# A change to a kernel

A Trainium2 kernel in Tile for eight cores. Each change is traced through the code before it is run; then its result is given, and at the end why.

## The inputs

From the reference program:

~~~python
kernel_name = 'mk_cond_resid_d2_seqx_r2_4a87ed'
_drawn_inputs = setup_float32
def setup_float32(seed: int=0):
    np.random.seed(seed)
    _w = jnp.asarray
    def _rec_inputs():
        import jax
        import jax.numpy as jnp
        _rk = jax.random.key(0)
        x = -0.000125 + 0.9999 * jax.random.normal(jax.random.fold_in(_rk, 1), (4, 1024, 512), jnp.float32)
        _lenS = 1024 - jax.random.randint(jax.random.fold_in(_rk, 7), (4,), 0, max(1, 1024 // 4) + 1, jnp.int32)
        _lenS2 = 1024 - jax.random.randint(jax.random.fold_in(_rk, 8), (4,), 0, max(1, 1024 // 4) + 1, jnp.int32)
        cond_1024 = 0.00513981 + 1.0024 * jax.random.normal(jax.random.fold_in(_rk, 11), (4, 512), jnp.float32)
        return (x, cond_1024)
    x, cond_1024 = _rec_inputs()
    def _L0_cond_setup():
        import jax, jax.numpy as jnp
        import numpy as np
        IN_FEATURES = 512
        OUT_FEATURES = 512
        BATCH = 32
        SEQ = 512
        EPS = 1e-08
        key = jax.random.key(0)
        k1, k2, k3 = jax.random.split(key, 3)
        Efou = jax.random.normal(k1, (BATCH, SEQ, IN_FEATURES), dtype=jnp.float32)
        y = jax.random.normal(k2, (BATCH, IN_FEATURES), dtype=jnp.float32)
        weight = jax.random.normal(k3, (IN_FEATURES, OUT_FEATURES), dtype=jnp.float32)
        return {'Efou': Efou, 'y': y, 'weight': weight}
    _L0_cond_all = _L0_cond_setup()
    _L0_cond_in = {k: v for k, v in _L0_cond_all.items() if k in ('weight',)}
    del _L0_cond_all
    def _L1_cond_setup():
        import jax, jax.numpy as jnp
        import numpy as np
        D, HS, HE, E, K = (512, 1024, 512, 8, 2)
        B, T = (4, 512)
        N_SHARED = 1
        key = jax.random.key(0)
        ks = jax.random.split(key, 9)
        g = lambda k, shape, s: jax.random.normal(k, shape, jnp.float32) * s
        return {'x': g(ks[0], (B, T, D), 1.0), 't_emb': g(ks[1], (B, D), 1.0), 'router_W': g(ks[2], (2 * D, E), 0.01), 'router_bias': jnp.zeros((E,), jnp.float32), 'w1': g(ks[3], (D, HS), 0.02), 'w3': g(ks[4], (D, HS), 0.02), 'w2': g(ks[5], (HS, D), 0.02), 'W1e': g(ks[6], (E, D, HE), 0.02), 'W2e': g(ks[7], (E, HE, D), 0.02)}
    _L1_cond_all = _L1_cond_setup()
    _L1_cond_in = {k: v for k, v in _L1_cond_all.items() if k in ('router_W', 'router_bias', 'w1', 'w3', 'w2', 'W1e', 'W2e')}
    del _L1_cond_all
    return {'x': x, 'cond_1024': cond_1024, 'L0_cond_weight': _L0_cond_in['weight'], 'L1_cond_router_W': _L1_cond_in['router_W'], 'L1_cond_router_bias': _L1_cond_in['router_bias'], 'L1_cond_w1': _L1_cond_in['w1'], 'L1_cond_w3': _L1_cond_in['w3'], 'L1_cond_w2': _L1_cond_in['w2'], 'L1_cond_W1e': _L1_cond_in['W1e'], 'L1_cond_W2e': _L1_cond_in['W2e']}
def setup_float32(seed=0):
    import zlib
    import numpy as np
    out = dict(_drawn_inputs(seed))
    spreads = {'L1_cond_router_bias': (0.0, 0.769)}
    factors = {'L1_cond_router_W': 19.985}
    for name, (base, spread) in spreads.items():
        noise = np.random.default_rng([zlib.crc32(name.encode()), seed]).standard_normal(out[name].shape)
        drawn = base * np.exp(spread * noise) if base else spread * noise
        out[name] = jnp.asarray(drawn.astype(out[name].dtype))
    for name, factor in factors.items():
        out[name] = (out[name] * factor).astype(out[name].dtype)
    return out
def setup_inputs():
    return {k: jnp.asarray(v).astype(jnp.bfloat16) for k, v in setup_float32(0).items()}
~~~

## The kernel

This version passes the check below.

~~~python
from contextlib import ExitStack
from concourse import bass, mybir
from concourse.libnrt import PhysicalAddress, get_dma_mask_from_physical, logical_to_physical_core_id
BF = mybir.dt.bfloat16
F32 = mybir.dt.float32
U32 = mybir.dt.uint32
I32 = mybir.dt.int32
ALU = mybir.AluOpType
ACTF = mybir.ActivationFunctionType
AX = mybir.AxisListType
T = 512
NT = 4
K = 4
MAXT = 15
BASET = 10
LATE = 7
NP = 8
def input_shard_spec():
    return {
        "x": (("core_a", "core_b"), "hbm", None),
        "cond_1024": (("core_a", "core_b"), None),
    }
def kernel(tc, ins, outs):
    nc = tc.nc
    V = nc.vector
    x, cond = ins["x"], ins["cond_1024"]
    out = outs[0]
    W0d, W1d, W2d = ins["L0_cond_weight"], ins["L1_cond_W1e"], ins["L1_cond_W2e"]
    xd = nc.dram_tensor("x2_rows", [T, 512], BF)
    yd = nc.dram_tensor("y_rows", [2 * T, 512], BF)
    with ExitStack() as es:
        C = es.enter_context(tc.sbuf_pool(name="const", bufs=1))
        W = es.enter_context(tc.sbuf_pool(name="work", bufs=2))
        S4 = es.enter_context(tc.sbuf_pool(name="silu", bufs=6))
        WR = es.enter_context(tc.sbuf_pool(name="w1ring", bufs=4))
        R = es.enter_context(tc.sbuf_pool(name="routed", bufs=3))
        PS = es.enter_context(tc.psum_pool(name="ps", bufs=2))
        PT = es.enter_context(tc.psum_pool(name="pt", bufs=2))
        PH = es.enter_context(tc.psum_pool(name="ph", bufs=2))
        PY = es.enter_context(tc.psum_pool(name="py", bufs=2))
        early = ExitStack()
        E = early.enter_context(tc.sbuf_pool(name="early", bufs=1))
        xn = E.tile([128, NT, 512], BF, name="xn")
        w0 = E.tile([128, K, 512], BF, name="w0")
        c4 = C.tile([4, 128], BF, name="c4")
        def load_w0(eng, j):
            eng.dma_start(out=w0[:, 2 * j:2 * j + 2, :],
                          in_=W0d[256 * j:256 * j + 256, :].rearrange("(k p) c -> p k c", p=128))
        nc.scalar.dma_start(out=c4[:], in_=cond[0, :].rearrange("(k p) -> k p", p=128))
        for j in range(2):
            nc.sync.dma_start(out=xn[:, 2 * j:2 * j + 2, :],
                              in_=x[0, 256 * j:256 * j + 256, :].rearrange("(i p) c -> p i c", p=128))
        load_w0(nc.scalar, 0)
        load_w0(nc.sync, 1)
        rw = C.tile([128, 8, 8], BF, name="rw")
        nc.sync.dma_start(out=rw[:], in_=ins["L1_cond_router_W"].rearrange("(k p) e -> p k e", p=128))
        rb = C.tile([128, 8], BF, name="rb")
        nc.sync.dma_start(out=rb[:], in_=ins["L1_cond_router_bias"][:].unsqueeze(0).to_broadcast([128, 8]))
        w1 = C.tile([128, K, 1024], BF, name="w1")
        w3 = C.tile([128, K, 1024], BF, name="w3")
        for j in range(2):
            c = slice(512 * j, 512 * j + 512)
            nc.sync.dma_start(out=w1[:, :, c], in_=ins["L1_cond_w1"][:, c].rearrange("(k p) c -> p k c", p=128))
            nc.sync.dma_start(out=w3[:, :, c], in_=ins["L1_cond_w3"][:, c].rearrange("(k p) c -> p k c", p=128))
        w2 = C.tile([128, 8, 512], BF, name="w2")
        nc.sync.dma_start(out=w2[:], in_=ins["L1_cond_w2"].rearrange("(k p) c -> p k c", p=128))
        ET = mybir.EngineType
        order = ExitStack()
        order.enter_context(tc.manual_schedule(engines={ET.PE, ET.DVE, ET.Activation, ET.Pool, ET.SP}))
        wz = C.tile([128, 512], BF, name="wz")
        V.memset(wz[:], 0.0)
        ones1 = C.tile([128, 1], BF, name="ones1")
        V.memset(ones1[:], 1.0)
        onesM = C.tile([128, 128], BF, name="onesM")
        V.memset(onesM[:], 1.0)
        mhalf = C.tile([128, K], F32, name="mhalf")
        V.memset(mhalf[:], -0.5)
        ident = C.tile([128, 128], BF, name="ident")
        nc.gpsimd.affine_select(out=ident[:], in_=onesM[:], pattern=[[1, 128]], compare_op=ALU.is_equal,
                                fill=0.0, base=0, channel_multiplier=-1)
        wu = PY.tile([128, 512], F32, name="py")
        for _ in range(6):
            nc.tensor.matmul(wu[:, :], wz[:, 0:128], wz[:, :], start=True, stop=True)
        dummy = C.tile([128, 1], F32, name="dummy")
        nc.scalar.activation(dummy[:], wz[:, 0:1], ACTF.Sigmoid)
        cps = PY.tile([128, K], BF, name="py")
        nc.tensor.transpose(cps[:, :], c4[:, :], ident[:4, :4])
        cT = C.tile([128, K], F32, name="cT")
        V.tensor_copy(cT[:], cps[:, :])
        ys = C.tile([128, K], F32, name="ys")
        V.tensor_scalar(out=ys[:], in0=cT[:], scalar1=float(512.0 ** -0.5), scalar2=None, op0=ALU.mult)
        xT = E.tile([128, K, T], BF, name="xT")
        we = E.tile([128, K, 512], BF, name="we")
        sq = E.tile([128, K, 512], BF, name="sq")
        tps = []
        for k in range(K):
            tp = (PT, PT, PS, PS)[k].tile([128, T], BF, name=("pt", "pt", "ps", "ps")[k])
            for i in range(NT):
                nc.tensor.transpose(tp[:, i * 128:(i + 1) * 128], xn[:, i, k * 128:(k + 1) * 128], ident[:])
            tps.append(tp)
        def make_we(k):
            V.tensor_scalar(out=we[:, k, :], in0=w0[:, k, :], scalar1=ys[:, k:k + 1], scalar2=None, op0=ALU.mult)
        V.tensor_copy(xT[:, 0, :], tps[0][:, :])
        nc.scalar.copy(xT[:, 1, :], tps[1][:, :])
        make_we(0)
        nc.scalar.activation(sq[:, 0, :], w0[:, 0, :], ACTF.Square, scale=ys[:, 0:1])
        V.tensor_copy(xT[:, 2, :], tps[2][:, :])
        nc.scalar.copy(xT[:, 3, :], tps[3][:, :])
        for k in range(1, K):
            make_we(k)
        nc.scalar.activation(sq[:, 2, :], w0[:, 2, :], ACTF.Square, scale=ys[:, 2:3])
        for k in (1, 3):
            V.tensor_tensor(out=sq[:, k, :], in0=we[:, k, :], in1=we[:, k, :], op=ALU.mult)
        cB = C.tile([128, K, 128], BF, name="cB")
        for k in range(K):
            nc.gpsimd.tensor_copy(cB[:, k, :], cT[:, k:k + 1].to_broadcast([128, 128]))
        ps4 = [P.tile([128, T], F32, name=n) for P, n in ((PT, "pt"), (PT, "pt"), (PH, "ph"), (PH, "ph"))]
        vps = PY.tile([128, K], F32, name="py")
        for k in range(K):
            for o in range(K):
                nc.tensor.matmul(ps4[o][:, :], we[:, k, o * 128:(o + 1) * 128], xT[:, k, :], start=k == 0, stop=k == K - 1)
            if k == 1:
                for o in range(K):
                    for j in range(K):
                        nc.tensor.matmul(vps[:, o:o + 1], sq[:, j, o * 128:(o + 1) * 128], ones1[:, :], start=j == 0, stop=j == K - 1)
        ve = C.tile([128, K], F32, name="ve")
        V.tensor_scalar(out=ve[:], in0=vps[:, :], scalar1=1e-8, scalar2=None, op0=ALU.add)
        d = C.tile([128, K], F32, name="d")
        nc.gpsimd.tensor_tensor(out=d[:], in0=ve[:], in1=mhalf[:], op=ALU.pow)
        def iota(name, shape, pattern, base=0, cm=0, dt=F32):
            t = C.tile(shape, dt, name=name)
            nc.gpsimd.iota(t[:], pattern=pattern, base=base, channel_multiplier=cm,
                           allow_small_or_imprecise_dtypes=True)
            return t
        iota8 = iota("iota8", [128, 8], [[1, 8]])
        iotaS = iota("iotaS", [128, 128], [[1, 128]], base=1, dt=BF)
        tneg = iota("tneg", [128, MAXT], [[-128, MAXT]], base=1)
        iotaT = iota("iotaT", [1, MAXT], [[1, MAXT]])
        iota512 = iota("iota512", [128, T], [[1, T]])
        thr = iota("thr", [128, 8, 4], [[0, 8], [128, 4]])
        MV = C.tile([128, NT, MAXT, 6], BF, name="MV")
        for j, step, base, cm in ((0, 0, 0, 1), (1, 128, 0, 0), (2, 0, 0, 0), (3, 0, 0, 1), (4, 128, -2048, 0)):
            nc.gpsimd.iota(MV[:, :, :, j:j + 1], pattern=[[step, NT], [0, MAXT], [0, 1]], base=base,
                           channel_multiplier=cm, allow_small_or_imprecise_dtypes=True)
        off = iota("off", [128, 2], [[2048, 2]])
        tri = C.tile([128, 128], BF, name="tri")
        nc.gpsimd.affine_select(out=tri[:], in_=onesM[:], pattern=[[1, 128]], compare_op=ALU.is_gt,
                                fill=0.0, base=0, channel_multiplier=-1)
        ut = C.tile([128, 8, 8], F32, name="ut")
        nc.gpsimd.memset(ut[:], 1.0)
        nc.gpsimd.affine_select(out=ut[:], in_=ut[:], pattern=[[1, 8], [-1, 8]], compare_op=ALU.is_ge,
                                fill=0.0, base=0, channel_multiplier=0)
        x2T = C.tile([128, K, T], BF, name="x2T")
        g = C.tile([128, 8, T], BF, name="g")
        sh = {}
        def shared_mm(h, w, pool, name, ks=range(K)):
            if (h, w) not in sh:
                sh[h, w] = pool.tile([128, T], F32, name=name)
            wt = w1 if w == 0 else w3
            for k in ks:
                nc.tensor.matmul(sh[h, w][:, :], wt[:, k, h * 128:(h + 1) * 128], x2T[:, k, :], start=k == 0, stop=k == K - 1)
        def shared_sig(h):
            sg = S4.tile([128, T], BF, name="sg")
            h1 = S4.tile([128, T], BF, name="h1")
            h3 = S4.tile([128, T], BF, name="h3")
            nc.scalar.activation(sg[:], sh[h, 0][:, :], ACTF.Sigmoid)
            nc.scalar.copy(h1[:], sh[h, 0][:, :])
            nc.scalar.copy(h3[:], sh[h, 1][:, :])
            def product():
                V.tensor_tensor(out=h1[:], in0=h1[:], in1=sg[:], op=ALU.mult)
                V.tensor_tensor(out=g[:, h, :], in0=h1[:], in1=h3[:], op=ALU.mult)
            return product
        def half(n):
            h, w = divmod(n, 2)
            shared_mm(h, w, PS, "ps")
            if w == 0:
                th = W.tile([128, T], F32, name="th")
                sl = W.tile([128, T], BF, name="slt")
                nc.scalar.activation(th[:], sh[h, 0][:, :], ACTF.Tanh, scale=0.5)
                V.scalar_tensor_tensor(out=sl[:], in0=th[:], scalar=1.0, in1=sh[h, 0][:, :], op0=ALU.add, op1=ALU.mult)
                sh[h, 2] = sl
            else:
                V.scalar_tensor_tensor(out=g[:, h, :], in0=sh[h, 1][:, :], scalar=0.5, in1=sh[h, 2][:], op0=ALU.mult, op1=ALU.mult)
        x2n = C.tile([128, NT, 512], BF, name="x2n")
        lp = PY.tile([128, NT, 8], F32, name="py")
        for i in range(NT):
            for k in range(K):
                nc.tensor.matmul(lp[:, i, :], cB[:, k, :], rw[:, 4 + k, :], start=i == 0 and k == 0, stop=False)
        tpn = {}
        def trans(i, ks=range(K)):
            if i not in tpn:
                tpn[i] = PT.tile([128, 512], BF, name="pt")
            for k in ks:
                nc.tensor.transpose(tpn[i][:, k * 128:(k + 1) * 128], x2T[:, k, i * 128:(i + 1) * 128], ident[:])
        for o in range(K):
            V.scalar_tensor_tensor(out=x2T[:, o, :], in0=ps4[o][:, :], scalar=d[:, o:o + 1], in1=xT[:, o, :],
                                   op0=ALU.mult, op1=ALU.add)
            for i in range(NT):
                nc.tensor.matmul(lp[:, i, :], x2T[:, o, i * 128:(i + 1) * 128], rw[:, o, :], start=False, stop=o == K - 1 and i == NT - 1)
            shared_mm(0, 0, PS, "ps", [o])
            shared_mm(0, 1, PS, "ps", [o])
        s = C.tile([128, NT, 8], F32, name="s")
        nc.scalar.activation(s[:], lp[:, :, :], ACTF.Sigmoid)
        trans(0)
        nc.scalar.copy(x2n[:, 0, :], tpn[0][:, :])
        trans(1)
        nc.scalar.copy(x2n[:, 1, :], tpn[1][:, :])
        shared_mm(1, 0, PH, "ph")
        mul = {0: shared_sig(0)}
        sel = C.tile([128, NT, 8], F32, name="sel")
        V.tensor_tensor(out=sel[:], in0=s[:], in1=rb[:].unsqueeze(1).to_broadcast([128, NT, 8]), op=ALU.add)
        m8 = C.tile([128, NT, 8], F32, name="m8")
        ix = C.tile([128, NT, 8], U32, name="ix")
        for i in range(NT):
            V.max(m8[:, i, :], sel[:, i, :])
        for i in range(NT):
            V.max_index(ix[:, i, :], m8[:, i, :], sel[:, i, :])
        OH = C.tile([128, 2, NT, 8], F32, name="OH")
        V.tensor_tensor(out=OH[:], in0=iota8[:].unsqueeze(1).unsqueeze(1).to_broadcast([128, 2, NT, 8]),
                        in1=ix[:, :, 0:2].rearrange("p i k -> p k i").unsqueeze(3).to_broadcast([128, 2, NT, 8]), op=ALU.is_equal)
        M = C.tile([128, NT, 8], BF, name="M")
        V.tensor_tensor(out=M[:], in0=OH[:, 0], in1=OH[:, 1], op=ALU.add)
        ct = PY.tile([128, 8], F32, name="py")
        rk = PY.tile([128, NT, 8], F32, name="py")
        for i in range(NT):
            nc.tensor.matmul(ct[:, :], onesM[:], M[:, i, :], start=i == 0, stop=i == NT - 1)
        for i in range(NT):
            nc.tensor.matmul(rk[:, i, :], tri[:], M[:, i, :], start=True, stop=i == 0)
            for j in range(i):
                nc.tensor.matmul(rk[:, i, :], onesM[:], M[:, j, :], start=False, stop=j == i - 1)
        trans(2)
        nc.scalar.copy(x2n[:, 2, :], tpn[2][:, :])
        trans(3)
        nc.scalar.copy(x2n[:, 3, :], tpn[3][:, :])
        for j in range(2):
            nc.sync.dma_start(out=xd[j * 256:j * 256 + 256, :].rearrange("(i p) c -> p i c", p=128),
                              in_=x2n[:, 2 * j:2 * j + 2, :])
        shared_mm(1, 1, PH, "ph")
        mul[1] = shared_sig(1)
        nv = C.tile([128, 2, 8], F32, name="nv")
        gt = C.tile([128, 8, 4], F32, name="gt")
        V.tensor_tensor(out=gt[:], in0=ct[:, :].unsqueeze(2).to_broadcast([128, 8, 4]), in1=thr[:], op=ALU.is_gt)
        V.tensor_scalar(out=nv[:, 1, :], in0=ct[:, :], scalar1=0.0, scalar2=None, op0=ALU.is_gt)
        V.reduce_sum(nv[:, 0, :], gt[:], axis=AX.X)
        cq = C.tile([128, 2, 8, 8], F32, name="cq")
        cum = C.tile([128, 2, 8], F32, name="cum")
        V.tensor_tensor(out=cq[:], in0=ut[:].unsqueeze(1).to_broadcast([128, 2, 8, 8]),
                        in1=nv[:].unsqueeze(2).to_broadcast([128, 2, 8, 8]), op=ALU.mult)
        V.reduce_sum(cum[:], cq[:], axis=AX.X)
        regx = C.tile([1, MAXT], I32, name="regx")
        la = C.tile([1, 2, MAXT, 8], F32, name="la")
        regs = C.tile([1, 16], I32, name="regs")
        rege = C.tile([1, 8], I32, name="rege")
        regn = C.tile([1, 2], I32, name="regn")
        le = C.tile([1, 8, 8], F32, name="le")
        V.tensor_tensor(out=le[:], in0=cum[0:1, 1, :].unsqueeze(1).to_broadcast([1, 8, 8]),
                        in1=iota8[0:1, :].unsqueeze(2).to_broadcast([1, 8, 8]), op=ALU.is_le)
        V.tensor_tensor(out=la[:, 0], in0=cum[0:1, 0, :].unsqueeze(1).to_broadcast([1, MAXT, 8]),
                        in1=iotaT[:].unsqueeze(2).to_broadcast([1, MAXT, 8]), op=ALU.is_le)
        excl = C.tile([128, 8], F32, name="excl")
        V.tensor_tensor(out=excl[:], in0=cum[:, 0, :], in1=nv[:, 0, :], op=ALU.subtract)
        lasta = C.tile([1, 1], F32, name="lasta")
        V.tensor_scalar(out=lasta[:], in0=cum[0:1, 1, 7:8], scalar1=-1.0, scalar2=None, op0=ALU.add)
        ea = C.tile([1, 8], F32, name="ea")
        V.reduce_sum(ea[:], le[:], axis=AX.X)
        spos = C.tile([128, NT, 8], F32, name="spos")
        V.scalar_tensor_tensor(out=spos[:], in0=excl[:].unsqueeze(1).to_broadcast([128, NT, 8]), scalar=128.0,
                               in1=rk[:, :, :], op0=ALU.mult, op1=ALU.add)
        V.tensor_scalar(out=rege[:], in0=ea[:], scalar1=7.0, scalar2=None, op0=ALU.min)
        sp2 = C.tile([128, 2, NT, 8], F32, name="sp2")
        V.tensor_tensor(out=sp2[:], in0=OH[:], in1=spos[:].unsqueeze(1).to_broadcast([128, 2, NT, 8]), op=ALU.mult)
        slot = C.tile([128, 2, NT], F32, name="slot")
        V.reduce_sum(slot[:], sp2[:], axis=AX.X)
        V.tensor_tensor(out=la[:, 1], in0=la[:, 0], in1=nv[0:1, 1, :].unsqueeze(1).to_broadcast([1, MAXT, 8]), op=ALU.mult)
        V.tensor_copy(regn[:], cum[0:1, :, 7])
        dp = C.tile([128, 2, NT, MAXT], F32, name="dp")
        V.tensor_tensor(out=dp[:], in0=slot[:].unsqueeze(3).to_broadcast([128, 2, NT, MAXT]),
                        in1=tneg[:].unsqueeze(1).unsqueeze(1).to_broadcast([128, 2, NT, MAXT]), op=ALU.add)
        at = C.tile([1, 2, MAXT], F32, name="at")
        V.reduce_sum(at[:], la[:], axis=AX.X)
        hh = C.tile([128, 2, NT, MAXT], F32, name="hh")
        V.scalar_tensor_tensor(out=hh[:], in0=dp[:], scalar=128.0, in1=dp[:], op0=ALU.is_le, op1=ALU.mult)
        V.tensor_scalar(out=regx[:], in0=at[:, 0], scalar1=7.0, scalar2=None, op0=ALU.min)
        V.tensor_scalar(out=regs[:, 0:MAXT], in0=at[:, 1], scalar1=lasta[:], scalar2=None, op0=ALU.min)
        q = C.tile([128, NT, MAXT], F32, name="q")
        V.tensor_tensor(out=q[:], in0=hh[:, 0], in1=hh[:, 1], op=ALU.max)
        V.tensor_scalar(out=MV[:, :, :, 5], in0=hh[:, 1], scalar1=0.0, scalar2=512.0, op0=ALU.is_gt, op1=ALU.mult)
        early.close()
        G = es.enter_context(tc.sbuf_pool(name="gathered", bufs=BASET))
        L = es.enter_context(tc.sbuf_pool(name="late", bufs=1))
        Ps, ips, idfs, xgs, dsts = {}, {}, {}, {}, {}
        def onehot(t):
            Ps[t] = R.tile([128, NT, 128], BF, name="P")
            for i in range(NT):
                V.tensor_scalar(out=Ps[t][:, i, :], in0=iotaS[:], scalar1=q[:, i, t:t + 1], scalar2=None, op0=ALU.is_equal)
        def inverse(t):
            ips[t] = PY.tile([128, 2, 3], F32, name="py")
            for i in range(NT):
                nc.tensor.matmul(ips[t][:, :, :], Ps[t][:, i, :], MV[:, i, t, :], start=i == 0, stop=i == NT - 1)
        def gather(t):
            idfs[t] = R.tile([128, 2], F32, name="idf")
            V.reduce_sum(idfs[t][:], ips[t][:, :, :], axis=AX.X)
            idx = G.tile([128, 2], I32, name="idx")
            V.tensor_tensor(out=idx[:], in0=idfs[t][:], in1=off[:], op=ALU.add)
            dsts[t] = idx
            xgs[t] = G.tile([128, 512], BF, name="xg")
            nc.gpsimd.indirect_dma_start(xgs[t][:], None, xd[:, :], bass.IndirectOffsetOnAxis(ap=idx[:, :1], axis=0))
        W2s = C.tile([128, 8, K, 512], BF, name="W2s")
        nact, W1t, puts, ylate, spread, zputs, lputs, dstl = [], {}, [], {}, {}, [], {}, {}
        bound = 2 * T - 1
        def behind(reg, t):
            ra = R.tile([1, 1], I32, name="ra")
            V.scalar_tensor_tensor(out=ra[:], in0=idfs[t][0:1, 0:1], scalar=0.0, in1=reg, op0=ALU.mult, op1=ALU.add)
            return ra[:]
        def fetch(dst, dram, src, **kw):
            ev = nc.sync.value_load(src, min_val=0, max_val=7)
            nc.sync.dma_start(out=dst, in_=dram[bass.ds(ev, 1)].rearrange("o (k p) c -> p (o k) c", p=128), **kw)
        def load_w1(t, after=None):
            W1t[t] = WR.tile([128, K, 512], BF, name="W1t")
            src = rege[0:1, 0:1] if t == 0 else regx[0:1, t:t + 1]
            fetch(W1t[t][:], W1d, src if after is None else behind(src, after))
        def load_w2(a, after=None):
            if a and not nact:
                nact.append(nc.sync.value_load(regn[0:1, 1:2]))
            src = rege[0:1, a:a + 1]
            fetch(W2s[:, a], W2d, src if after is None else behind(src, after), **({"cond": nact[0] > a} if a else {}))
        st = {}
        def transposed(src, name):
            tp = PT.tile([128, K, 128], BF, name="pt")
            for k in range(K):
                nc.tensor.transpose(tp[:, k, :], src[:, k * 128:(k + 1) * 128], ident[:])
            dst = R.tile([128, K, 128], BF, name=name)
            V.tensor_copy(dst[:], tp[:, :, :])
            return dst
        def stage_a(t):
            if t:
                v = nc.tensor.value_load(regs[0:1, t:t + 1], min_val=0, max_val=min(t, 7))
                st[t] = [W2s[:, bass.ds(v, 1)]]
            else:
                st[t] = [W2s[:, 0:1]]
            st[t].append(transposed(xgs[t], "xgT"))
        def stage_b(t):
            ph = PH.tile([128, K, 128], F32, name="ph")
            for h in range(K):
                for k in range(K):
                    nc.tensor.matmul(ph[:, h, :], W1t[t][:, k, h * 128:(h + 1) * 128], st[t][1][:, k, :],
                                     start=k == 0, stop=k == K - 1)
            he = R.tile([128, K, 128], BF, name="he")
            nc.scalar.activation(he[:], ph[:, :, :], ACTF.Gelu)
            st[t].append(he)
        def scatter(t, rows, at, apart):
            put = nc.gpsimd.indirect_dma_start(yd[:, :], bass.IndirectOffsetOnAxis(ap=at, axis=0), rows[:], None,
                                               bounds_check=bound, oob_is_err=False)
            for other in apart:
                tc.declare_no_dep(put.ins, other.ins, reason="the rows of two tiles are disjoint")
            return put
        def stage_d(t):
            py = PY.tile([128, 512], F32, name="py")
            for h in range(K):
                nc.tensor.matmul(py[:, :], st[t][2][:, h, :], st[t][0][:, :, h, :], start=h == 0, stop=h == K - 1)
            late = LATE <= t < BASET
            y = L.tile([128, 512], BF, name=f"y{t}") if late else R.tile([128, 512], BF, name="y")
            nc.scalar.copy(y[:], py[:, :])
            if late:
                ylate[t] = y
                lputs[t] = scatter(t, y, dstl[t][:], puts + list(lputs.values()))
            else:
                puts.append(scatter(t, y, dsts[t][:, 1:2], puts + zputs + list(lputs.values())))
        def steady(t, t0, t1):
            stage_b(t)
            if t > t0:
                stage_d(t - 1)
            if t + 2 < t1:
                stage_a(t + 2)
        def last_block(a, b):
            ps = []
            for wt in (w1, w3):
                p = PT.tile([128, b - a], F32, name="pt")
                for k in range(K):
                    nc.tensor.matmul(p[:, :], wt[:, k, 896:1024], x2T[:, k, a:b], start=k == 0, stop=k == K - 1)
                ps.append(p)
            th = W.tile([128, b - a], F32, name="th7")
            sl = W.tile([128, b - a], BF, name="sl7")
            nc.scalar.activation(th[:], ps[0][:, :], ACTF.Tanh, scale=0.5)
            V.scalar_tensor_tensor(out=sl[:], in0=th[:], scalar=1.0, in1=ps[0][:, :], op0=ALU.add, op1=ALU.mult)
            V.scalar_tensor_tensor(out=g[:, 7, a:b], in0=ps[1][:, :], scalar=0.5, in1=sl[:], op0=ALU.mult, op1=ALU.mult)
        nhalf = [12]
        def fill():
            half(nhalf[0])
            nhalf[0] += 1
        load_w1(0)
        load_w2(0)
        onehot(0)
        onehot(1)
        shared_mm(2, 0, PS, "ps")
        shared_mm(2, 1, PS, "ps")
        mul[2] = shared_sig(2)
        shared_mm(3, 0, PH, "ph")
        inverse(0)
        gather(0)
        onehot(2)
        load_w1(1, 0)
        shared_mm(3, 1, PH, "ph")
        mul[3] = shared_sig(3)
        inverse(1)
        gather(1)
        onehot(3)
        load_w2(1, 1)
        shared_mm(4, 0, PS, "ps")
        inverse(2)
        gather(2)
        onehot(4)
        load_w1(2, 2)
        shared_mm(4, 1, PS, "ps")
        mul[4] = shared_sig(4)
        inverse(3)
        gather(3)
        onehot(5)
        load_w2(2, 3)
        shared_mm(5, 0, PH, "ph")
        inverse(4)
        stage_a(0)
        gather(4)
        onehot(6)
        load_w1(3, 4)
        shared_mm(5, 1, PS, "ps")
        mul[5] = shared_sig(5)
        nc.scalar.activation(dummy[:], wz[:, 0:1], ACTF.Gelu)
        inverse(5)
        gather(5)
        onehot(7)
        load_w2(3, 5)
        stage_b(0)
        inverse(6)
        gather(6)
        stage_a(1)
        onehot(8)
        inverse(7)
        gather(7)
        onehot(9)
        fill()
        stage_b(1)
        inverse(8)
        gather(8)
        stage_a(2)
        for t in range(4, BASET):
            load_w1(t)
            if t < 8:
                load_w2(t)
        stage_d(0)
        inverse(9)
        gather(9)
        fill()
        for t in range(LATE, BASET):
            zputs.append(scatter(t, wz, dsts[t][:, 1:2], puts + zputs))
            early_tok = R.tile([128, 1], F32, name="early_tok")
            V.tensor_scalar(out=early_tok[:], in0=idfs[t][:, 0:1], scalar1=128.0 * (t - LATE + 1), scalar2=2048.0,
                            op0=ALU.is_lt, op1=ALU.mult)
            dstl[t] = C.tile([128, 1], I32, name=f"dstl{t}")
            V.scalar_tensor_tensor(out=dstl[t][:], in0=early_tok[:], scalar=2048.0, in1=idfs[t][:, 1:2], op0=ALU.add, op1=ALU.add)
        stage_b(2)
        stage_a(3)
        mul[0]()
        stage_d(1)
        gq = C.tile([128, 2, NT, 8], F32, name="gq")
        V.tensor_tensor(out=gq[:], in0=OH[:], in1=s[:].unsqueeze(1).to_broadcast([128, 2, NT, 8]), op=ALU.mult)
        ss = C.tile([128, 2, NT], F32, name="ss")
        V.reduce_sum(ss[:], gq[:], axis=AX.X)
        dn = C.tile([128, NT], F32, name="dn")
        V.tensor_tensor(out=dn[:], in0=ss[:, 0], in1=ss[:, 1], op=ALU.add)
        ok = C.tile([128, NT], F32, name="ok")
        V.tensor_scalar(out=ok[:], in0=dn[:], scalar1=1e-9, scalar2=None, op0=ALU.is_gt)
        hf = C.tile([128, NT], F32, name="hf")
        V.tensor_scalar(out=hf[:], in0=ok[:], scalar1=-0.5, scalar2=0.5, op0=ALU.mult, op1=ALU.add)
        rc = C.tile([128, NT], F32, name="rc")
        V.tensor_scalar(out=rc[:], in0=dn[:], scalar1=1e-9, scalar2=None, op0=ALU.add)
        V.reciprocal(rc[:], rc[:])
        V.tensor_tensor(out=rc[:], in0=rc[:], in1=ok[:], op=ALU.mult)
        gate = C.tile([128, 2, NT], F32, name="gate")
        V.tensor_tensor(out=gate[:], in0=ss[:], in1=rc[:].unsqueeze(1).to_broadcast([128, 2, NT]), op=ALU.mult)
        V.tensor_tensor(out=gate[:], in0=gate[:], in1=hf[:].unsqueeze(1).to_broadcast([128, 2, NT]), op=ALU.add)
        GL = C.tile([128, 2, NT, BASET - LATE], F32, name="GL")
        for k in range(2):
            V.scalar_tensor_tensor(out=GL[:, k], in0=hh[:, k, :, LATE:BASET], scalar=0.0,
                                   in1=gate[:, k].unsqueeze(2).to_broadcast([128, NT, BASET - LATE]), op0=ALU.is_gt, op1=ALU.mult)
        GS = C.tile([128, NT, BASET - LATE], BF, name="GS")
        V.tensor_tensor(out=GS[:], in0=GL[:, 0], in1=GL[:, 1], op=ALU.add)
        V.tensor_scalar(out=gate[:], in0=gate[:], scalar1=1.0 / 3.0, scalar2=None, op0=ALU.mult)
        stage_b(3)
        stage_a(4)
        mul[1]()
        stage_d(2)
        stage_a(5)
        for t in range(4, BASET):
            if t - 2 in mul:
                mul[t - 2]()
            steady(t, 0, BASET)
            if t == 6:
                ntv = nc.values_load(regn[0:1, 0:1])
            if t == 5:
                gsp = PT.tile([128, BASET - LATE], F32, name="pt")
                for u in range(LATE, BASET):
                    for i in range(NT):
                        nc.tensor.matmul(gsp[:, u - LATE:u - LATE + 1], Ps[u][:, i, :], GS[:, i, u - LATE:u - LATE + 1],
                                         start=i == 0, stop=i == NT - 1)
                gs = C.tile([128, BASET - LATE], F32, name="gs")
                V.tensor_copy(gs[:], gsp[:, :])
                for u in range(LATE, BASET):
                    spread[u] = L.tile([128, T], BF, name=f"spread{u}")
                    V.tensor_scalar(out=spread[u][:], in0=iota512[:], scalar1=idfs[u][:, 0:1],
                                    scalar2=gs[:, u - LATE:u - LATE + 1], op0=ALU.is_equal, op1=ALU.mult)
        last_block(0, 256)
        stage_d(BASET - 1)
        def extra(t0, t1):
            for t in range(t0, t1):
                load_w1(t)
                onehot(t)
                inverse(t)
                gather(t)
            stage_a(t0)
            stage_a(t0 + 1)
            for t in range(t0, t1):
                steady(t, t0, t1)
            stage_d(t1 - 1)
        with tc.If(ntv > BASET):
            extra(BASET, BASET + 2)
            with tc.If(ntv > BASET + 2):
                extra(BASET + 2, MAXT)
        mine = [C.tile([128, 256], BF, name=f"mine{j}") for j in range(NP)]
        every = [C.tile([128, 7, 256], BF, name=f"every{j}") for j in range(NP)]
        yc = []
        for i in range(NT):
            yc.append(L.tile([128, 2, 512], BF, name=f"yc{i}"))
            load = nc.sync.dma_start(out=yc[i][:], in_=yd[:, :].rearrange("(k i p) c -> i p k c", k=2, i=NT)[i])
            for t in range(LATE + i, BASET):
                tc.declare_no_dep(load.ins, lputs[t].ins, reason="the rows for these tokens stay out of this scatter")
        for j in range(NP):
            i, c = j // 2, slice(j % 2 * 256, j % 2 * 256 + 256)
            if j % 2 == 0 and i >= 2:
                last_block(i * 128, i * 128 + 128)
            p = (PS if i % 2 else PY).tile([128, 256], F32, name="ps" if i % 2 else "py")
            for h in range(7):
                nc.tensor.matmul(p[:, :], g[:, h, i * 128:(i + 1) * 128], w2[:, h, c], start=h == 0, stop=False)
            for u in range(LATE + i, BASET):
                nc.tensor.matmul(p[:, :], spread[u][:, i * 128:(i + 1) * 128], ylate[u][:, c], start=False, stop=False)
            nc.tensor.matmul(p[:, :], g[:, 7, i * 128:(i + 1) * 128], w2[:, 7, c], start=False, stop=True)
            if j % 2 == 0:
                pre = W.tile([128, 512], F32, name="pre")
                for k in range(2):
                    V.scalar_tensor_tensor(out=pre[:], in0=yc[i][:, k, :], scalar=gate[:, k, i:i + 1],
                                           in1=pre[:] if k else x2n[:, i, :], op0=ALU.mult, op1=ALU.add)
            V.scalar_tensor_tensor(out=mine[j][:], in0=p[:, :], scalar=1.0 / 3.0, in1=pre[:, c],
                                   op0=ALU.mult, op1=ALU.add)
        order.close()
        ov = out[:, :, :].flatten().rearrange("(r i p h c) -> i h p r c", r=8, i=NT, p=128, h=2)
        with tc.collective(replica_groups=[list(range(8))], shared_outs=[e[:] for e in every], sems=NP) as cc:
            for arm in tc.SwitchCoreId([mybir.EngineType.Pool], n=128):
                rank = arm.logical % 8
                root = logical_to_physical_core_id(arm.logical - rank, arm.node_id_4, trn_type="TRN2")
                if rank:
                    to = PhysicalAddress.from_phys(root, arm.node_id_4)
                    mask = get_dma_mask_from_physical(arm.pa.phys, root)
                    for j in range(NP):
                        cc.remote_dma(every[j][:, rank - 1, :], mine[j][:], remote_sem=cc.sems[j], pid=to.pnc,
                                      routing_id=to.rid, dma_engine_mask=mask)
                else:
                    cc.wait_entry_barrier(synchronizes=[])
                    inc = 0
                    for r in range(1, 8):
                        src = logical_to_physical_core_id(arm.logical + r, arm.node_id_4, trn_type="TRN2")
                        inc += bin(get_dma_mask_from_physical(src, root)).count("1")
                    for j in range(NP):
                        cc.wait_inc(cc.sems[j], inc, acquire=[every[j][:]])
        pid = nc.sync.partition_id()
        with tc.If(pid == 0):
            for j in range(NP):
                nc.sync.dma_start(out=ov[j // 2, j % 2, :, 0, :], in_=mine[j][:])
                nc.sync.dma_start(out=ov[j // 2, j % 2, :, 1:8, :], in_=every[j][:])
~~~

## The check

Each version is built for the chip and then run in the instruction-level simulator with its race detector on. The run must end, and the outputs must be finite and agree with the reference within bounds. A version can fail by a data race, a semaphore race, a deadlock, NaN or inf, wrong values, a read of memory that it has not written, or a refusal by the build. The simulator fills memory that was never written with NaN and refuses most reads of bytes that still belong to an earlier tile. Tile gives a tile its slot at its first write; tiles of one tag take their slots in the order in which the code first writes them, while other ready work may be reordered; a deadlock over slots is found when the kernel is built.

## Change 1, to the kernel above

~~~diff
--- before.py
+++ after.py
@@ -345,7 +345,8 @@
                 for k in range(K):
                     nc.tensor.matmul(ph[:, h, :], W1t[t][:, k, h * 128:(h + 1) * 128], st[t][1][:, k, :],
                                      start=k == 0, stop=k == K - 1)
-            he = R.tile([128, K, 128], BF, name="he")
+            held = BASET - 2 <= t < BASET
+            he = L.tile([128, K, 128], BF, name=f"he{t}") if held else R.tile([128, K, 128], BF, name="he")
             nc.scalar.activation(he[:], ph[:, :, :], ACTF.Gelu)
             st[t].append(he)
         def scatter(t, rows, at, apart):
@@ -363,9 +364,10 @@
             nc.scalar.copy(y[:], py[:, :])
             if late:
                 ylate[t] = y
-                lputs[t] = scatter(t, y, dstl[t][:], puts + list(lputs.values()))
             else:
                 puts.append(scatter(t, y, dsts[t][:, 1:2], puts + zputs + list(lputs.values())))
+        def late_scatter(t):
+            lputs[t] = scatter(t, ylate[t], dstl[t][:], puts + list(lputs.values()))
         def steady(t, t0, t1):
             stage_b(t)
             if t > t0:
@@ -462,6 +464,11 @@
         stage_a(3)
         mul[0]()
         stage_d(1)
+        stage_b(3)
+        stage_a(4)
+        mul[1]()
+        stage_d(2)
+        stage_a(5)
         gq = C.tile([128, 2, NT, 8], F32, name="gq")
         V.tensor_tensor(out=gq[:], in0=OH[:], in1=s[:].unsqueeze(1).to_broadcast([128, 2, NT, 8]), op=ALU.mult)
         ss = C.tile([128, 2, NT], F32, name="ss")
@@ -486,12 +493,7 @@
         GS = C.tile([128, NT, BASET - LATE], BF, name="GS")
         V.tensor_tensor(out=GS[:], in0=GL[:, 0], in1=GL[:, 1], op=ALU.add)
         V.tensor_scalar(out=gate[:], in0=gate[:], scalar1=1.0 / 3.0, scalar2=None, op0=ALU.mult)
-        stage_b(3)
-        stage_a(4)
-        mul[1]()
-        stage_d(2)
-        stage_a(5)
-        for t in range(4, BASET):
+        for t in range(4, BASET - 1):
             if t - 2 in mul:
                 mul[t - 2]()
             steady(t, 0, BASET)
@@ -509,8 +511,7 @@
                     spread[u] = L.tile([128, T], BF, name=f"spread{u}")
                     V.tensor_scalar(out=spread[u][:], in0=iota512[:], scalar1=idfs[u][:, 0:1],
                                     scalar2=gs[:, u - LATE:u - LATE + 1], op0=ALU.is_equal, op1=ALU.mult)
-        last_block(0, 256)
-        stage_d(BASET - 1)
+        stage_b(BASET - 1)
         def extra(t0, t1):
             for t in range(t0, t1):
                 load_w1(t)
@@ -526,6 +527,12 @@
             extra(BASET, BASET + 2)
             with tc.If(ntv > BASET + 2):
                 extra(BASET + 2, MAXT)
+        late_scatter(LATE)
+        stage_d(BASET - 2)
+        late_scatter(BASET - 2)
+        last_block(0, 256)
+        stage_d(BASET - 1)
+        late_scatter(BASET - 1)
         mine = [C.tile([128, 256], BF, name=f"mine{j}") for j in range(NP)]
         every = [C.tile([128, 7, 256], BF, name=f"every{j}") for j in range(NP)]
         yc = []
~~~

### Trace

1. The diff in order.
- `stage_b`: for t = 8 and 9, `he` becomes an L tile `he8`/`he9`, [128, 4, 128] bf16, 1024 bytes each. Other t keep R tag "he".
- `stage_d`: a late tile still writes `y{t}` and `ylate[t]`, but no longer scatters.
- `late_scatter(t)`: new, writes `yd` by `dstl[t]` and fills `lputs[t]`.
- `stage_b(3)`, `stage_a(4)`, `mul[1]()`, `stage_d(2)`, `stage_a(5)` move ahead of the gate block.
- The steady loop covers t = 4..8. `stage_b(9)` follows it alone.
- `last_block(0, 256)` and `stage_d(9)` move behind the `tc.If`, as do `stage_d(8)` and all three late scatters.

2. Are all stages still called once? Loop t=4: b(4), d(3), a(6). t=5: b(5), d(4), a(7), then `gsp`. t=7: b(7), d(6), a(9). t=8: b(8), d(7), and 10 < 10 is false. Then b(9). After the If come d(8) and d(9). Explicit calls cover b(0..3), d(0..2), a(0..5). `mul` keys 2..5 are met at t=4..7 and 0, 1 explicitly; `ntv` is loaded at t=6. Every stage appears exactly once.

3. Does the moved gate block lose a producer or come too late? It reads `OH`, `s` and `hh`, all written earlier. Its first consumer outside itself is `gsp` at t=5, which reads `GS`. That follows the block in program order, and the manual order keeps each engine in written order. `stage_b(3)` needs W1t[3] and xgT of tile 3, both issued before. `stage_d(2)` needs `he` of tile 2, from `stage_b(2)` above. No cycle is made.

4. Does `he` survive until its read? If `he8` were in R with three slots, an extra block with t = 10, 11, 12 could rotate over it. Both held tiles are in L under their own names, written by the Gelu on ScalarE and read by TensorE in `stage_d`. `held` is false for t ≥ 10, so those tiles take R. R "he" now sees 0..7, then 10 onward; all of 0..7 are consumed by d(7), before the If. The bytes are safe.

5. `st[8][0]` and `st[9][0]` are `W2s[:, bass.ds(v, 1)]`, with v loaded on TensorE at a(8) and a(9), before the If. The uses now lie behind it. Could the conditional define them on one path only? No: both loads are at top level and dominate both paths. `extra` writes only `st[10]` and above and loads no W2 block. This adds two live TensorE values over the If, a small number; the Trainium skill does not say how many registers there are.

6. Other rings across the conditional. `idf`, R with 3 slots: `idfs[7..9]` are last read at t=5 by `spread`, and `dstl` has its own const tiles. `P`: `Ps[7..9]` are last read at t=5 by `gsp`. `idx` in G has 10 slots; extra t=10..14 takes slots of earlier tiles, whose scatters by `idx` are before. W1t[9] is consumed by b(9) before `load_w1(10)`. PSUM: "pt", "ph" and "py" have two slots each, eight banks in all with "ps"; `stage_d(8)` takes a "py" slot after earlier "py" tiles were evacuated. No live accumulator crosses the If.

7. Space. Rounded to 32 bytes: C: big tiles 106,496 (w1, w3, w2 24,576; x2T, g, x2n 16,384; W2s 32,768; mine and every 32,768) plus small tiles 12,640, giving 119,136. W is 13,312, S4 18,432, WR 16,384, R 3 x 4192 = 12,576, G 10 x 1056 = 10,560. L was 14,336 and becomes 16,384. The total is 206,784. The page "SBUF — State Buffer" of the Trainium skill gives about 208 KiB usable. It fits by about 6,000 bytes.

8. Scatter addresses. For a used slot, `idfs[:, 1]` is token + 512k - 2048. `dstl` adds 2048, plus 2048 more where token < 128 * (t - 6). With `bound` 1023, tile 7 skips tokens 0..127, tile 8 skips 0..255, tile 9 skips 0..383. An unused slot sums to 0 and gives 4096, out of bounds, so it is dropped. None of this depends on when the scatter runs.

9. Can a late scatter race with the zero scatter into the same rows? `apart` for it is `puts + list(lputs.values())`; `zputs` is absent, so the dependency on the zero scatters stays. That matters, since the "DMA: Bandwidth & Descriptors" page of the Trainium skill says that two DMAs on one queue are not ordered without a completion wait. The wait stays.

10. And against the extra tiles' scatters? Formerly those came later and excluded `lputs`. Now `lputs` is empty there, and the late scatter excludes `puts`, which by then holds the scatters inside the If. The pair is the same with direction reversed. Each (token, k) has one slot, so rows of tile 7 and tile 12 are disjoint, whether or not the branch ran. The exclusion names instructions in a conditional; if the branch is skipped they never write.

11. The `yc` loads. Load 0 excludes lputs 7, 8, 9; load 1 excludes 8, 9 and waits for 7; load 2 waits for 7, 8; load 3 for all. Load i reads only tokens 128i..128i+127, and tile t ≥ 7 + i drops all of those by step 8. The keys exist because the three late scatters precede this loop. Do the puts and zeros remain awaited by load 0? They are not in its exclusions. The zeros it reads are supplemented by `spread[u]` matmuls for u ≥ 7 + i, with `ylate[u]` written in d(7), d(8), d(9) first.

12. `last_block(0, 256)` writes `g[:, 7, 0:256]`. The first reader is the final matmul of j=0, after it. Blocks 2 and 3 are still made at j=4 and j=6. The "pt" slots are free by then, the extra tiles' copies being ahead of it.

13. Weighing: the rings, values, addresses and space close. The riskiest access is the late scatter behind the conditional, into `yd` rows zeroed earlier. It is closed by `puts + list(lputs.values())` leaving out `zputs`, by disjoint rows, and by the unchanged exclusions on the loads. What remains is how the builder treats a declaration reaching into the If, and longer-lived TensorE values. The forecast is a pass.

Verdict before the run: it passes the check (chance of passing: 83 in 100).

### Result

The version passed the check.

## Why change 1 passed

A near version deadlocked:

~~~text
concourse.bass_interp.DeadlockException: Deadlock detected!
Tile he_1534 (needed by I-1426, BassTileConditionalBlock from kernel.py::525) is waiting for a slot of tag 'he' (without tag= or offset=, a tile's tag is its name) of pool 'routed' (bufs=3); only 2 of that tag's slots are held (by he_1398, he_1424), but this control-flow block can't start until as many are free as its body uses.
If the tiles on a line above must be live at the same time, raise bufs= for their tag or give some of them another tag.
Core 0, ins I-1799, InstRegisterMove from kernel.py::352 deadlocked waiting for instruction I-1426, BassTileConditionalBlock from kernel.py::525 to start in instruction I-1799
[cut]
~~~

From that version to this one:

~~~diff
--- before.py
+++ after.py
@@ -346,5 +346,6 @@
                     nc.tensor.matmul(ph[:, h, :], W1t[t][:, k, h * 128:(h + 1) * 128], st[t][1][:, k, :],
                                      start=k == 0, stop=k == K - 1)
-            he = R.tile([128, K, 128], BF, name="he")
+            held = BASET - 2 <= t < BASET
+            he = L.tile([128, K, 128], BF, name=f"he{t}") if held else R.tile([128, K, 128], BF, name="he")
             nc.scalar.activation(he[:], ph[:, :, :], ACTF.Gelu)
             st[t].append(he)
~~~

The weakest place is the slots of tag `he`. `stage_b(8)` and `stage_b(9)` write their Gelu tiles before `tc.If(ntv > BASET)`, but `stage_d(BASET - 2)` and `stage_d(BASET - 1)` read them behind it. Both stay live across the block.

The rule behind the message: a control-flow block cannot start until as many slots of a tag are free as its body uses, `bufs` at most, where a slot already held by a tile that the body uses counts as free. In the near version both tiles came from `R` (`bufs=3`), so the two held tiles, `he_1398` and `he_1424`, left one slot. By the code they are tiles 8 and 9, the only ones of that tag written before the If and read behind it. The body needs more: in `extra(BASET, BASET + 2)`, `stage_b(10)` and `stage_b(11)` write two tiles. The nested call writes three. The If waited for a slot whose reader stood behind the If in the manual order. The cycle exists whether or not the branch would be taken.

`held = BASET - 2 <= t < BASET` with `L.tile(..., name=f"he{t}")` gives each held tile its own tag. `he0` to `he7` are all read by `stage_d(7)`, so all three slots of tag `he` come free for the body.

The late scatters hold too: `apart` omits `zputs`, and the `yc` exclusions match the rows that `dstl` drops.

On a chip. No chip run of this version is shown, and a pass in the simulator leaves that open.

The trace in hindsight. The forecast was right. Step 4 decided it: it found the private tiles and that `he0` to `he7` are consumed before the If. Its reason for needing them is false: "could rotate over it". Here Tile does not overwrite the live tile; the block is refused its slots and the build deadlocks.

Step 13 is false in "The riskiest access is the late scatter": the near version, with the same scatters, stopped on two held slots of three.

The counts in steps 2, 8 and 11 recount correctly, as does 206,784 bytes with about 6,000 left in step 7. The result settles, for the check, step 13's two doubts, the declaration reaching into the If and the longer-lived TensorE values; both rested on unprinted builder behaviour.

To carry over. When a change moves a tile's last read behind a `tc.If`, count for that tag the slots held across the block and the tiles its body uses, nested blocks included. Where the body uses `bufs` tiles or more, as here, no slot may be held across the block by a tile that the body does not use, even if the branch may never be taken.
